# Attention front end: key products, rotation and squares moved ahead of the query ones, with the feature-map waits re-divided

A Trainium2 kernel in raw Bass, reviewed for correctness before it was run.

## The reference

~~~python
import numpy as np
import jax
import jax.numpy as jnp
def _softmax(x, axis=-1):
    return jax.nn.softmax(x, axis=axis)
def _gelu(x):
    return jax.nn.gelu(x, approximate=True)
def _silu(x):
    return jax.nn.silu(x)
def _sigmoid(x):
    return jax.nn.sigmoid(x)
def _layernorm(x, axis=-1, eps=1e-05):
    m = jnp.mean(x, axis=axis, keepdims=True)
    v = jnp.var(x, axis=axis, keepdims=True)
    return (x - m) / jnp.sqrt(v + eps)
def _scatter_add(tgt, idx, src, axis=0):
    return tgt.at[idx].add(src)
def _segment_sum(src, seg, n):
    return jax.ops.segment_sum(src, seg, n)
kernel_name = 'mk_sandwich_d2_jaxref_r8_ade8a8'
def setup_inputs(seed: int=0):
    np.random.seed(seed)
    _w = jnp.asarray
    def _L0_attn_setup():
        import math
        import jax, jax.numpy as jnp
        import numpy as np
        EPS = 1e-06
        NB_FEATURES = 32
        NUM_HEADS = 16
        def fwht(x):
            shape = x.shape
            P = shape[-1]
            h = 1
            while h < P:
                x = x.reshape(shape[:-1] + (-1, 2 * h))
                a, b = (x[..., :h], x[..., h:])
                x = jnp.concatenate([a + b, a - b], axis=-1).reshape(shape)
                h *= 2
            return x
        def apply_rope(q, k):
            C, H, L, D = q.shape
            dtype = q.dtype
            freqs = 10000.0 ** (-jnp.arange(0, D, 2, dtype=dtype) / D)
            pos = jnp.arange(L - 1, dtype=dtype)[:, None]
            ang = pos * freqs
            cos, sin = (jnp.cos(ang), jnp.sin(ang))
            def rot(t):
                ts = t[..., 1:, :]
                t1, t2 = (ts[..., 0::2], ts[..., 1::2])
                re = t1 * cos - t2 * sin
                im = t1 * sin + t2 * cos
                rs = jnp.stack([re, im], axis=-1).reshape(ts.shape)
                return jnp.concatenate([t[..., :1, :], rs], axis=-2)
            return (rot(q), rot(k))
        def sorf_phi(x, signs, scales, m):
            C, H, L, D = x.shape
            R, P = (signs.shape[1], signs.shape[-1])
            x_p = x if D == P else jnp.pad(x, ((0, 0), (0, 0), (0, 0), (0, P - D)))
            inv = 1.0 / math.sqrt(P)
            s1 = signs[None, :, :, 0, None, :]
            s2 = signs[None, :, :, 1, None, :]
            s3 = signs[None, :, :, 2, None, :]
            g = (scales * inv)[None, :, :, None, :]
            t = fwht(x_p[:, :, None, :, :] * s1) * inv
            t = fwht(t * s2) * inv
            t = fwht(t * s3) * inv
            block = t * g
            phi = block.transpose(0, 1, 3, 2, 4).reshape(C, H, L, R * P)[..., :m]
            x_norm_sq = jnp.sum(x * x, axis=-1, keepdims=True) / 2.0
            return jnp.exp(phi - x_norm_sq) / math.sqrt(m)
        key = jax.random.key(seed)
        ks = jax.random.split(key, 5)
        C, L, E = (4, 512, 128)
        H, D = (NUM_HEADS, 128 // NUM_HEADS)
        P = 64
        R = 4
        x = jax.random.normal(ks[0], (C, L, E), dtype=jnp.float32)
        w_qkv = jax.random.normal(ks[1], (3 * E, E), dtype=jnp.float32) / math.sqrt(E)
        w_out = jax.random.normal(ks[2], (E, E), dtype=jnp.float32) / math.sqrt(E)
        sorf_signs = (2.0 * jax.random.randint(ks[3], (H, R, 3, P), 0, 2) - 1.0).astype(jnp.float32)
        sorf_scales = jax.random.normal(ks[4], (H, R, P), dtype=jnp.float32)
        return {'x': x, 'w_qkv': w_qkv, 'w_out': w_out, 'sorf_signs': sorf_signs, 'sorf_scales': sorf_scales}
    _L0_attn_in = _L0_attn_setup()
    def _L0_ffn_setup():
        import jax, jax.numpy as jnp
        import numpy as np
        DIM = 128
        def _reference_tuple_inner(x, W_r, W_k, W_v, mu_r, mu_k):
            B, T, C = x.shape
            x_prev = jnp.concatenate([jnp.zeros((B, 1, C), x.dtype), x[:, :-1, :]], axis=1)
            xr = mu_r * x + (1.0 - mu_r) * x_prev
            xk = mu_k * x + (1.0 - mu_k) * x_prev
            r = jax.nn.sigmoid(jnp.einsum('btc,dc->btd', xr, W_r))
            k = jnp.einsum('btc,dc->btd', xk, W_k)
            k_act = jnp.square(jax.nn.relu(k))
            out = r * jnp.einsum('btc,dc->btd', k_act, W_v)
            new_state = x[:, -1, :]
            return (out, new_state)
        key = jax.random.key(seed)
        ks = jax.random.split(key, 6)
        B, T, C = (8, 256, DIM)
        x = jax.random.normal(ks[0], (B, T, C), dtype=jnp.float32)
        s = 1.0 / np.sqrt(C)
        W_r = jax.random.uniform(ks[1], (C, C), jnp.float32, -s, s)
        W_k = jax.random.uniform(ks[2], (C, C), jnp.float32, -s, s)
        W_v = jax.random.uniform(ks[3], (C, C), jnp.float32, -s, s)
        mu_r = jax.random.uniform(ks[4], (C,), jnp.float32)
        mu_k = jax.random.uniform(ks[5], (C,), jnp.float32)
        return {'x': x, 'W_r': W_r, 'W_k': W_k, 'W_v': W_v, 'mu_r': mu_r, 'mu_k': mu_k}
    _L0_ffn_in = _L0_ffn_setup()
    def _L1_attn_setup():
        import jax, jax.numpy as jnp
        import numpy as np
        key = jax.random.key(seed)
        k_u, k_wl, k_b, k_c = jax.random.split(key, 4)
        B_, T, D, N = (4, 512, 128, 32)
        u = jax.random.normal(k_u, (B_, T, D), dtype=jnp.float32)
        Wl = jax.random.normal(k_wl, (N, D), dtype=jnp.float32) * 0.02
        bl = jnp.full((N,), 2.0, dtype=jnp.float32)
        xav_b = 0.5 * np.sqrt(6.0 / (D + N))
        Wb = jax.random.uniform(k_b, (N, D), dtype=jnp.float32, minval=-xav_b, maxval=xav_b)
        xav_c = 0.5 * np.sqrt(6.0 / (N + D))
        Wc = jax.random.uniform(k_c, (D, N), dtype=jnp.float32, minval=-xav_c, maxval=xav_c)
        Dp = jnp.zeros((D,), dtype=jnp.float32)
        return {'u': u, 'Wl': Wl, 'bl': bl, 'Wb': Wb, 'Wc': Wc, 'Dp': Dp}
    _L1_attn_in = _L1_attn_setup()
    def _L1_ffn_setup():
        import jax, jax.numpy as jnp
        import numpy as np
        B, S, D = (1, 256, 128)
        E, K, F = (8, 2, 176)
        NS = 2
        SCALE = 2.5
        def _swiglu_mlp(x, wg, wu, wd):
            return jax.nn.silu(x @ wg) * (x @ wu) @ wd
        key = jax.random.key(seed)
        ks = jax.random.split(key, 8)
        s = 0.02
        return {'hidden_states': jax.random.normal(ks[0], (B, S, D), jnp.float32), 'gate_w': jax.random.normal(ks[1], (E, D), jnp.float32) * s, 'w_gate': jax.random.normal(ks[2], (E, D, F), jnp.float32) * s, 'w_up': jax.random.normal(ks[3], (E, D, F), jnp.float32) * s, 'w_down': jax.random.normal(ks[4], (E, F, D), jnp.float32) * s, 'sw_gate': jax.random.normal(ks[5], (D, F * NS), jnp.float32) * s, 'sw_up': jax.random.normal(ks[6], (D, F * NS), jnp.float32) * s, 'sw_down': jax.random.normal(ks[7], (F * NS, D), jnp.float32) * s}
    _L1_ffn_in = _L1_ffn_setup()
    _d = {'L0_attn_x': _L0_attn_in['x'], 'L0_attn_w_qkv': _L0_attn_in['w_qkv'], 'L0_attn_w_out': _L0_attn_in['w_out'], 'L0_attn_sorf_signs': _L0_attn_in['sorf_signs'], 'L0_attn_sorf_scales': _L0_attn_in['sorf_scales'], 'L0_ffn_W_r': _L0_ffn_in['W_r'], 'L0_ffn_W_k': _L0_ffn_in['W_k'], 'L0_ffn_W_v': _L0_ffn_in['W_v'], 'L0_ffn_mu_r': _L0_ffn_in['mu_r'], 'L0_ffn_mu_k': _L0_ffn_in['mu_k'], 'L1_attn_Wl': _L1_attn_in['Wl'], 'L1_attn_bl': _L1_attn_in['bl'], 'L1_attn_Wb': _L1_attn_in['Wb'], 'L1_attn_Wc': _L1_attn_in['Wc'], 'L1_attn_Dp': _L1_attn_in['Dp'], 'L1_ffn_gate_w': _L1_ffn_in['gate_w'], 'L1_ffn_w_gate': _L1_ffn_in['w_gate'], 'L1_ffn_w_up': _L1_ffn_in['w_up'], 'L1_ffn_w_down': _L1_ffn_in['w_down'], 'L1_ffn_sw_gate': _L1_ffn_in['sw_gate'], 'L1_ffn_sw_up': _L1_ffn_in['sw_up'], 'L1_ffn_sw_down': _L1_ffn_in['sw_down']}
    _x0 = _d['L0_attn_x']
    _d['L0_attn_x'] = jax.random.normal(jax.random.fold_in(jax.random.key(seed), 1), (8, 1024, 128), dtype=_x0.dtype)
    del _x0
    return _d
def reference(L0_attn_x, L0_attn_w_qkv, L0_attn_w_out, L0_attn_sorf_signs, L0_attn_sorf_scales, L0_ffn_W_r, L0_ffn_W_k, L0_ffn_W_v, L0_ffn_mu_r, L0_ffn_mu_k, L1_attn_Wl, L1_attn_bl, L1_attn_Wb, L1_attn_Wc, L1_attn_Dp, L1_ffn_gate_w, L1_ffn_w_gate, L1_ffn_w_up, L1_ffn_w_down, L1_ffn_sw_gate, L1_ffn_sw_up, L1_ffn_sw_down):
    def _L0_attn_ref(x, w_qkv, w_out, sorf_signs, sorf_scales):
        import math
        import jax, jax.numpy as jnp
        import numpy as np
        EPS = 1e-06
        NB_FEATURES = 32
        NUM_HEADS = 16
        def fwht(x):
            shape = x.shape
            P = shape[-1]
            h = 1
            while h < P:
                x = x.reshape(shape[:-1] + (-1, 2 * h))
                a, b = (x[..., :h], x[..., h:])
                x = jnp.concatenate([a + b, a - b], axis=-1).reshape(shape)
                h *= 2
            return x
        def apply_rope(q, k):
            C, H, L, D = q.shape
            dtype = q.dtype
            freqs = 10000.0 ** (-jnp.arange(0, D, 2, dtype=dtype) / D)
            pos = jnp.arange(L - 1, dtype=dtype)[:, None]
            ang = pos * freqs
            cos, sin = (jnp.cos(ang), jnp.sin(ang))
            def rot(t):
                ts = t[..., 1:, :]
                t1, t2 = (ts[..., 0::2], ts[..., 1::2])
                re = t1 * cos - t2 * sin
                im = t1 * sin + t2 * cos
                rs = jnp.stack([re, im], axis=-1).reshape(ts.shape)
                return jnp.concatenate([t[..., :1, :], rs], axis=-2)
            return (rot(q), rot(k))
        def sorf_phi(x, signs, scales, m):
            C, H, L, D = x.shape
            R, P = (signs.shape[1], signs.shape[-1])
            x_p = x if D == P else jnp.pad(x, ((0, 0), (0, 0), (0, 0), (0, P - D)))
            inv = 1.0 / math.sqrt(P)
            s1 = signs[None, :, :, 0, None, :]
            s2 = signs[None, :, :, 1, None, :]
            s3 = signs[None, :, :, 2, None, :]
            g = (scales * inv)[None, :, :, None, :]
            t = fwht(x_p[:, :, None, :, :] * s1) * inv
            t = fwht(t * s2) * inv
            t = fwht(t * s3) * inv
            block = t * g
            phi = block.transpose(0, 1, 3, 2, 4).reshape(C, H, L, R * P)[..., :m]
            x_norm_sq = jnp.sum(x * x, axis=-1, keepdims=True) / 2.0
            return jnp.exp(phi - x_norm_sq) / math.sqrt(m)
        C, L, E = x.shape
        H = NUM_HEADS
        D = E // H
        qkv = x @ w_qkv.T
        q, k, v = jnp.split(qkv, 3, axis=-1)
        to_heads = lambda t: t.reshape(C, L, H, D).transpose(0, 2, 1, 3)
        q, k, v = (to_heads(q), to_heads(k), to_heads(v))
        q, k = apply_rope(q, k)
        q_phi = sorf_phi(q, sorf_signs, sorf_scales, NB_FEATURES)
        k_phi = sorf_phi(k, sorf_signs, sorf_scales, NB_FEATURES)
        S = jnp.einsum('chlm,chld->chmd', k_phi, v)
        sum_k = jnp.sum(k_phi, axis=2)
        numer = jnp.einsum('chlm,chmd->chld', q_phi, S)
        denom = jnp.maximum(jnp.einsum('chlm,chm->chl', q_phi, sum_k), EPS)
        out_heads = numer / denom[..., None]
        out = out_heads.transpose(0, 2, 1, 3).reshape(C, L, E)
        return out @ w_out.T
    def _L0_ffn_ref(x, W_r, W_k, W_v, mu_r, mu_k):
        import jax, jax.numpy as jnp
        import numpy as np
        DIM = 128
        def _reference_tuple_inner(x, W_r, W_k, W_v, mu_r, mu_k):
            B, T, C = x.shape
            x_prev = jnp.concatenate([jnp.zeros((B, 1, C), x.dtype), x[:, :-1, :]], axis=1)
            xr = mu_r * x + (1.0 - mu_r) * x_prev
            xk = mu_k * x + (1.0 - mu_k) * x_prev
            r = jax.nn.sigmoid(jnp.einsum('btc,dc->btd', xr, W_r))
            k = jnp.einsum('btc,dc->btd', xk, W_k)
            k_act = jnp.square(jax.nn.relu(k))
            out = r * jnp.einsum('btc,dc->btd', k_act, W_v)
            new_state = x[:, -1, :]
            return (out, new_state)
        return _reference_tuple_inner(x, W_r, W_k, W_v, mu_r, mu_k)[0]
    def _L1_attn_ref(u, Wl, bl, Wb, Wc, Dp):
        import jax, jax.numpy as jnp
        import numpy as np
        lam = jax.nn.sigmoid(jnp.einsum('btd,nd->btn', u, Wl) + bl)
        Bu = jnp.einsum('btd,nd->btn', u, Wb)
        def step(h, inp):
            lam_t, bu_t = inp
            h = lam_t * h + bu_t
            return (h, h)
        h0 = jnp.zeros((u.shape[0], Wl.shape[0]), dtype=u.dtype)
        _, H = jax.lax.scan(step, h0, (jnp.swapaxes(lam, 0, 1), jnp.swapaxes(Bu, 0, 1)))
        H = jnp.swapaxes(H, 0, 1)
        y = jnp.einsum('btn,dn->btd', H, Wc) + u * Dp
        return y
    def _L1_ffn_ref(hidden_states, gate_w, w_gate, w_up, w_down, sw_gate, sw_up, sw_down):
        import jax, jax.numpy as jnp
        import numpy as np
        B, S, D = (1, 256, 128)
        E, K, F = (8, 2, 176)
        NS = 2
        SCALE = 2.5
        def _swiglu_mlp(x, wg, wu, wd):
            return jax.nn.silu(x @ wg) * (x @ wu) @ wd
        identity = hidden_states
        x = hidden_states.reshape(-1, hidden_states.shape[-1])
        T = x.shape[0]
        logits = x.astype(jnp.float32) @ gate_w.astype(jnp.float32).T
        scores = jax.nn.softmax(logits, axis=-1)
        topk_w, topk_i = jax.lax.top_k(scores, K)
        topk_w = topk_w / (topk_w.sum(-1, keepdims=True) + 1e-20) * SCALE
        combine = jnp.zeros((T, E), jnp.float32).at[jnp.arange(T)[:, None], topk_i].set(topk_w)
        g = jax.nn.silu(jnp.einsum('td,edf->etf', x, w_gate)) * jnp.einsum('td,edf->etf', x, w_up)
        expert_out = jnp.einsum('etf,efd->etd', g, w_down)
        y = jnp.einsum('te,etd->td', combine, expert_out).astype(x.dtype)
        y = y.reshape(identity.shape)
        return y + _swiglu_mlp(identity, sw_gate, sw_up, sw_down)
    x = L0_attn_x
    x = x + _layernorm(_L0_attn_ref(_layernorm(x, axis=-1), L0_attn_w_qkv, L0_attn_w_out, L0_attn_sorf_signs, L0_attn_sorf_scales), axis=-1)
    x = x + _layernorm(_L0_ffn_ref(_layernorm(x, axis=-1), L0_ffn_W_r, L0_ffn_W_k, L0_ffn_W_v, L0_ffn_mu_r, L0_ffn_mu_k), axis=-1)
    x = x + _layernorm(_L1_attn_ref(_layernorm(x, axis=-1), L1_attn_Wl, L1_attn_bl, L1_attn_Wb, L1_attn_Wc, L1_attn_Dp), axis=-1)
    x = x + _layernorm(_L1_ffn_ref(_layernorm(x, axis=-1), L1_ffn_gate_w, L1_ffn_w_gate, L1_ffn_w_up, L1_ffn_w_down, L1_ffn_sw_gate, L1_ffn_sw_up, L1_ffn_sw_down), axis=-1)
    return x
_drawn_inputs = setup_inputs
def setup_inputs(seed=0):
    import zlib
    import numpy as np
    out = dict(_drawn_inputs(seed))
    spreads = {'L1_attn_bl': (2.0, 0.2), 'L1_attn_Dp': (0.0, 0.1)}
    factors = {}
    for name, (base, spread) in spreads.items():
        noise = np.random.default_rng([zlib.crc32(name.encode()), seed]).standard_normal(out[name].shape)
        drawn = base * np.exp(spread * noise) if base else spread * noise
        out[name] = jnp.asarray(drawn.astype(out[name].dtype))
    for name, factor in factors.items():
        out[name] = (out[name] * factor).astype(out[name].dtype)
    return out
~~~

## The kernel before

This version passed the check below.

Parts that the change does not touch are left out, as marked.

~~~python
from contextlib import ExitStack
import numpy as np
import concourse.bass as bass
from concourse import mybir
F32 = mybir.dt.float32
F32R = mybir.dt.float32r
ALU = mybir.AluOpType
ACT = mybir.ActivationFunctionType
P = 128
B, L, D = 8, 1024, 128
TB = 512
TPB = TB // P
NB = B * L // TB
BPS = L // TB
H, DH = 16, 8
M = 32
PP = 64
HH = H // 2
GH = P // M
NG = H // GH
VW = DH + 1
NS = 32
E, F = 8, 176
SF = 352
EQ = P // E
JE = F // EQ
HF = E * F + SF
NJ = -(-HF // P)
LAST = HF - (NJ - 1) * P
LN_EPS = 1e-5
DEN_EPS = 1e-6
TOP_EPS = 1e-20
ROUTE_SCALE = 2.5
C_ID = 0
C_HAD = C_ID + P
C_M8 = C_HAD + PP
C_M4 = C_M8 + HH
C_COS = C_M4 + GH
C_SIN = C_COS + L
C_N = C_SIN + L
def rows(j):
    return P if j < NJ - 1 else LAST
def build(nc, x, wqkv, wout, consts, s1c, s23, scl, wr, wk, wv, mu, wlb, bl, wc, dp, gate, wg, wu, wd, out):
    ctx = ExitStack()
    with ctx:
        def sb(name, shape, dt=F32):
            return ctx.enter_context(nc.sbuf_tensor(name, shape, dt))
        def sem(name):
            return ctx.enter_context(nc.semaphore(name))
        banks = [ctx.enter_context(nc.psum_tensor(f"bank{i}", [P, TB], F32)) for i in range(8)]
# ... lines 51 to 122 left out
            dve.tensor_tensor(m[:, par, :, 0], s[:, :, 1], s[:, :, 4], ALU.add)
            dve.wait_ge(seen, 4 * b + 2)
            dve.scalar_tensor_tensor(out=m[:, par, :, 4], in0=m[:, par, :, 2], scalar=D / 4.0,
                                     in1=m[:, par, :, 2], op0=ALU.mult, op1=ALU.mult).then_inc(seen, 2)
            dve.wait_ge(seen, 4 * b + 4)
            dve.tensor_tensor(m[:, par, :, 1], m[:, par, :, 3], m[:, par, :, 4], ALU.add).then_inc(done, 1)
        def root(pool, ready, done, m, r, n, b, par, eps=LN_EPS):
            pool.wait_ge(ready, b + 1)
            pool.tensor_tensor(n[:, par, :], m[:, par, :, 0], mhalf[:, 0:TPB], ALU.mult).then_inc(done, 1)
            pool.tensor_scalar(r[:, par, 0, :], m[:, par, :, 1], 1.0 / D, eps, ALU.mult, ALU.add).then_inc(done, 1)
            pool.wait_ge(done, 4 * b + 2)
            pool.tensor_tensor(r[:, par, 1, :], r[:, par, 0, :], mhalf[:, 0:TPB], ALU.pow).then_inc(done, 1)
            pool.wait_ge(done, 4 * b + 3)
            pool.tensor_tensor(r[:, par, 2, :], n[:, par, :], r[:, par, 1, :], ALU.mult).then_inc(done, 1)
        LR, LC, LB, LQ, LK, LF = 1, 2, 3, 4, 5, 6
        na, nya, nb, nyb, ncx, nyc, nr, nx = (Norm(n) for n in ("na", "nya", "nb", "nyb", "nc", "nyc", "nr", "nx"))
        def stats(dve, n, b, par, src, seen, done, ready=None):
            if ready is not None:
                dve.wait_ge(ready, b + 1)
            for i in range(TPB):
                ins = dve.bn_stats(n.st[:, par, i, :], src(i))
            ins.then_inc(seen, 1)
            aggregate(dve, n.st, n.m, par, seen, done, b)
        def normalise(dve, ph, n, b, par, dst):
            dve.wait_ge(ph.rs, 4 * b + 4)
            after(dve, ph.tr, b)
            for i in range(TPB):
                ins = dve.tensor_scalar(dst[:, i, :], tile(xres, b, i), n.r[:, par, 1, i:i + 1],
                                        n.r[:, par, 2, i:i + 1], ALU.mult, ALU.add)
            ins.then_inc(ph.xn, 1)
        def transpose(pe, ph, b, src):
            pe.wait_ge(ph.xn, b + 1)
            for i in range(TPB):
                ins = pe.transpose(banks[0][:, i * P:(i + 1) * P], src[:, i, :], ident)
            ins.then_inc(ph.tr, 1)
        def apply(act, ph, n, b, par, y, dst):
            act.wait_ge(ph.yrs, 4 * b + 4)
            after(act, ph.xa, b)
            for i in range(TPB):
                ins = act.activation(dst[:, i * P:(i + 1) * P], y[:, i * P:(i + 1) * P], ACT.Identity,
                                     scale=n.r[:, par, 1, i:i + 1], bias=n.r[:, par, 2, i:i + 1])
            ins.then_inc(ph.tmp, 1)
        p_seen, d_seen = sem("p_seen"), sem("d_seen")
        def add_residual(pool, ph, b, src):
            pool.wait_ge(ph.tmp, b + 1)
            pool.nop().then_inc(p_seen, 1)
            pool.tensor_tensor(blk(xres, b), blk(xres, b), src[:, :], ALU.add).then_inc(ph.xa, 1)
        wqkv_sb = sb("wqkv_sb", [P, 5 * D])
        xna = sb("xna", [P, TPB, D])
        xta = sb("xta", [P, TB])
        cat_q = sb("cat_q", [P, 2, 2, TB])
        cat_k = sb("cat_k", [P, 2, TB])
        rot = sb("rot", [P, 2, TB])
        vals = sb("vals", [P, TPB, H, VW])
        kphi = sb("kphi", [P, 2, H * M])
        qphi = sb("qphi", [P, 2, TB])
        s_even = sb("s_even", [P, H * VW])
        s_all = sb("s_all", [P, H * VW])
        sbd = sb("sbd", [P, NG, GH, VW])
        den = sb("den", [P, 2, TPB, HH])
        rden = sb("rden", [P, 2, TPB, HH])
        o_sb = sb("o_sb", [P, TPB, H, DH])
        ot_sb = sb("ot_sb", [P, TB])
        ya = sb("ya", [P, TB])
        tmpa = sb("tmpa", [P, TB])
        a_q, a_qs = sem("a_q"), sem("a_qs")
        a_rot = sem("a_rot")
        a_catr = sem("a_catr")
        a_cats = sem("a_cats")
        a_vp, a_v = sem("a_vp"), sem("a_v")
        a_ones = sem("a_ones")
        a_fk, a_ek = sem("a_fk"), sem("a_ek")
        a_s = sem("a_s")
        a_sum = sem("a_sum")
        a_state = sem("a_state")
        a_fq, a_eq = sem("a_fq"), sem("a_eq")
        a_o = sem("a_o")
        a_den = sem("a_den")
        a_on = sem("a_on")
        a_ot, a_ots = sem("a_ot"), sem("a_ots")
        a_yc = sem("a_yc")
        OW = HH * VW
        def a_front_pe(pe, b):
            after(pe, a_ots, blocks(b - LF + LQ + 1))
            if isinstance(b, int):
                after(pe, a_v, b)
            transpose(pe, A, b, xna)
        def a_products_pe(pe, b, n):
            if n == 0:
                pe.wait_ge(A.xt, b + 1)
                after(pe, b_kr, blocks(b - LF + LB + 1))
                after(pe, c_th, blocks(b - LF + LC + 1))
                if isinstance(b, int):
                    after(pe, a_rot, 4 * b)
            else:
                pe.wait_ge(a_rot, 4 * b + 2)
            pe.matmul(banks[5][:, :], wqkv_sb[:, 2 * n * D:(2 * n + 1) * D], xta[:, :],
                      start=True, stop=True).then_inc(a_q, 1)
            pe.matmul(banks[6][:, :], wqkv_sb[:, (2 * n + 1) * D:(2 * n + 2) * D], xta[:, :],
                      start=True, stop=True).then_inc(a_qs, 1)
        def a_values_pe(pe, b):
            after(pe, r_xl, blocks(b - LF + LR + 1))
            for i in range(TPB):
                ins = pe.matmul(banks[0][:, i * P:(i + 1) * P], xta[:, i * P:(i + 1) * P],
                                wqkv_sb[:, 4 * D:5 * D], start=True, stop=True)
            ins.then_inc(a_vp, 1)
        def a_bank_pe(pe, i, bank):
            if bank == 5:
                after(pe, b_kr, blocks(i + LB))
            elif bank == 6:
                after(pe, c_yc, blocks(i + LC))
            elif bank == 7:
                after(pe, Bp.y, blocks(i + LB))
                if isinstance(i, int):
                    after(pe, a_yc, blocks(i + LQ))
        def a_keys_pe(pe, b, steps):
            for i in steps:
                if i < 2:
                    a_bank_pe(pe, b - LK, 5 + i)
                if i == 0:
                    pe.wait_ge(a_cats, 2 * b + 2)
                if i < TPB:
                    if i >= 2:
                        pe.wait_ge(a_ek, TPB * b + i - 1)
                    for h in range(2):
                        ins = pe.matmul(banks[5 + i % 2][:, h * HH * M:(h + 1) * HH * M],
                                        cat_k[:, h, i * P:(i + 1) * P], feat[:, h, :, :], start=True, stop=True)
                    ins.then_inc(a_fk, 1)
                if i >= 2:
                    a_state_pe(pe, b, i - 2)
            if TPB in steps:
                a_state_pe(pe, b, TPB - 1)
        def a_state_pe(pe, b, i):
            if i == 0:
                a_bank_pe(pe, b - LK, 7)
                pe.wait_ge(a_v, b + 1)
            pe.wait_ge(a_ek, TPB * b + i + 1)
            for g in range(NG):
                ins = pe.matmul(banks[7][:, g * GH * VW:(g + 1) * GH * VW],
                                kphi[:, i % 2, g * P:(g + 1) * P], vals[:, i, g * GH:(g + 1) * GH, :],
                                start=(i == 0 and g == 0), stop=True, skip_group_check=True)
            ins.then_inc(a_s, 1)
        def a_query_pe(pe, b, par, steps):
            def features(g):
                if g < 2:
                    after(pe, a_ek, TPB * blocks(b - LQ + LK + 1))
                else:
                    pe.wait_ge(a_eq, NG * b + g - 1)
                pe.matmul(banks[5 + g % 2][:, :], feat[:, g // 2, (g % 2) * GH:(g % 2 + 1) * GH, :],
                          cat_q[:, par, g // 2, :], start=True, stop=True).then_inc(a_fq, 1)
            def outputs(g):
                pe.wait_ge(a_eq, NG * b + g + 1)
                if g == 0:
                    pe.wait_ge(a_state, blocks(b + 2))
                elif g == 2:
                    after(pe, x_cw, blocks(b - LQ + 1))
                    if isinstance(b, int):
                        after(pe, a_v, blocks(b - LQ + LF))
                        after(pe, Bp.xt, blocks(b - LQ + LB + 1))
                        after(pe, C.xt, blocks(b - LQ + LC + 1))
                bank = banks[7] if g < 2 else banks[0]
                for i in range(TPB):
                    c = i * OW + g % 2 * GH * VW
                    ins = pe.matmul(bank[:, c:c + GH * VW], qphi[:, g % 2, i * P:(i + 1) * P], sbd[:, g, :, :],
                                    start=True, stop=True)
                ins.then_inc(a_o, 1)
            for g in steps:
                if isinstance(b, int) and b - LQ + LK >= NB:
                    if g < 2:
                        a_bank_pe(pe, b - LQ, 5 + g)
                    if g == 1:
                        a_bank_pe(pe, b - LQ, 7)
                if g < NG:
                    features(g)
                if g >= 1:
                    outputs(g - 1)
        def a_back_pe(pe, b):
            pe.wait_ge(a_on, 2 * b + 2)
            for i in range(TPB):
                ins = pe.transpose(banks[0][:, i * P:(i + 1) * P],
                                   o_sb[:, i, :, :].rearrange("p h d -> p (h d)"), ident)
            ins.then_inc(a_ot, 1)
        def a_out_pe(pe, b):
            pe.wait_ge(a_ots, b + 1)
            if isinstance(b, int) and b == 0:
                pe.wait_ge(s_wA, 4 * 16)
            for i in range(TPB):
                ins = pe.matmul(banks[7][:, i * P:(i + 1) * P], ot_sb[:, i * P:(i + 1) * P], wout_sb[:, :],
                                start=True, stop=True)
            ins.then_inc(A.y, 1)
        def a_cat_dve(dve, b, par, n):
            pos = par * TB
            if isinstance(b, int) and b == 0 and n == 0:
                dve.wait_ge(s_rope, 16)
            dve.wait_ge(a_q, 2 * b + n + 1)
            after(dve, a_catr, 2 * b + n)
            dve.tensor_tensor(rot[:, 0, :], banks[5][:, :], cst[:, C_COS + pos:C_COS + pos + TB],
                              ALU.mult).then_inc(a_rot, 1)
            dve.wait_ge(a_qs, 2 * b + n + 1)
            dve.tensor_tensor(rot[:, 1, :], banks[6][:, :], cst[:, C_SIN + pos:C_SIN + pos + TB],
                              ALU.mult).then_inc(a_rot, 1)
            dve.wait_ge(a_rot, 4 * b + 2 * n + 2)
            if n == 0:
                after(dve, a_fq, NG * (b - 1))
            else:
                after(dve, a_fk, TPB * b)
            for h in range(2):
                dst = cat_k[0:PP, h, :] if n else cat_q[0:PP, par, h, :]
                ins = dve.tensor_tensor(dst, rot[h * PP:(h + 1) * PP, 0, :], rot[h * PP:(h + 1) * PP, 1, :],
                                        ALU.add)
            ins.then_inc(a_catr, 1)
        def a_state_dve(dve, b, par):
            dve.wait_ge(a_s, TPB * (b + 1))
            if par == 0:
                dve.tensor_copy(s_even[:, :], banks[7][:, 0:H * VW]).then_inc(a_state, 1)
                return
            dve.wait_ge(a_state, b)
            dve.tensor_tensor(s_all[:, :], banks[7][:, 0:H * VW], s_even[:, :], ALU.add).then_inc(a_sum, 2)
            dve.wait_ge(a_sum, b + 1)
            after(dve, a_o, NG * (b - 1))
            dve.tensor_tensor(sbd[:, :, :, :], s_all[:, :].rearrange("p (g h v) -> p g h v", g=NG, h=GH),
                              cst[:, C_M4:C_M4 + GH].unsqueeze(1).unsqueeze(3).broadcast_to([P, NG, GH, VW]),
                              ALU.mult).then_inc(a_state, 1)
        def a_divide_dve(dve, b, n):
            v = banks[0 if n else 7][:, 0:TPB * OW].rearrange("p (t h v) -> p t h v", t=TPB, h=HH)
            dve.wait_ge(a_o, NG * b + 2 * n + 2)
            dve.tensor_scalar(den[:, n, :, :], v[:, :, :, DH], DEN_EPS, None, ALU.max).then_inc(a_den, 1)
            dve.wait_ge(a_den, 4 * b + 2 * n + 1)
            dve.reciprocal(rden[:, n, :, :], den[:, n, :, :]).then_inc(a_den, 1)
            dve.wait_ge(a_den, 4 * b + 2 * n + 2)
            after(dve, a_ot, b)
            dve.tensor_tensor(o_sb[:, :, n * HH:(n + 1) * HH, :], v[:, :, :, 0:DH],
                              rden[:, n, :, :].unsqueeze(3).broadcast_to([P, TPB, HH, DH]),
                              ALU.mult).then_inc(a_on, 1)
        def a_xt_act(act, b):
            act.wait_ge(A.tr, b + 1)
            after(act, a_vp, b)
            act.activation(xta[:, :], banks[0][:, :], ACT.Copy).then_inc(A.xt, 1)
        def a_squares_q_act(act, b, par):
            act.wait_ge(a_catr, 2 * b + 1)
            for h in range(2):
                ins = act.activation(cat_q[PP:P, par, h, :], cat_q[0:PP, par, h, :], ACT.Square)
            ins.then_inc(a_cats, 1)
        def a_squares_k_act(act, b):
            act.wait_ge(a_catr, 2 * b + 2)
            for h in range(2):
                ins = act.activation(cat_k[PP:P, h, :], cat_k[0:PP, h, :], ACT.Square)
            ins.then_inc(a_cats, 1)
        def a_values_act(act, b):
            act.wait_ge(a_vp, b + 1)
            after(act, a_s, TPB * b)
            act.activation(vals[:, :, :, 0:DH].rearrange("p t h v -> p (t h) v"),
                           banks[0][:, :].rearrange("p (t h v) -> p (t h) v", t=TPB, h=H),
                           ACT.Copy).then_inc(a_v, 1)
        def a_keys_act(act, b, tiles):
            for i in tiles:
                act.wait_ge(a_fk, TPB * b + i + 1)
                after(act, a_s, TPB * b + i - 1)
                act.activation(kphi[:, i % 2, :], banks[5 + i % 2][:, :], ACT.Exp).then_inc(a_ek, 1)
        def a_query_act(act, b, groups):
            for g in groups:
                act.wait_ge(a_fq, NG * b + g + 1)
                after(act, a_o, NG * b + g - 1)
                act.activation(qphi[:, g % 2, :], banks[5 + g % 2][:, :], ACT.Exp).then_inc(a_eq, 1)
        def a_back_act(act, b):
            act.wait_ge(a_ot, b + 1)
            after(act, A.y, b)
            act.activation(ot_sb[:, :], banks[0][:, :], ACT.Copy).then_inc(a_ots, 1)
        def a_y_act(act, b):
            act.wait_ge(A.y, b + 1)
            after(act, A.tmp, b)
            act.activation(ya[:, :], banks[7][:, :], ACT.Copy).then_inc(a_yc, 1)
        def b_front_pe(pe, b):
            after(pe, r_sub, 2 * blocks(b - LB + LR))
            if isinstance(b, int):
                after(pe, a_v, blocks(b - LB + LF))
                if b == 0:
                    pe.wait_ge(s_wB, 4 * 16)
            transpose(pe, Bp, b, xnb)
        def c_front_pe(pe, b):
            after(pe, Bp.xt, blocks(b - LC + LB + 1))
            if isinstance(b, int):
                after(pe, r_sub, 2 * blocks(b - LC + LR))
                if b == 0:
                    pe.wait_ge(s_wC, 5 * 16)
            transpose(pe, C, b, xnc)
        def r_front_pe(pe, b):
            after(pe, A.xt, blocks(b - LR + LF + 1))
            if isinstance(b, int):
                after(pe, a_ots, blocks(b - LR + LQ + 1))
                after(pe, x_cw, blocks(b - LR + 1))
                after(pe, Bp.xt, blocks(b - LR + LB + 1))
                after(pe, C.xt, blocks(b - LR + LC + 1))
            transpose(pe, R, b, xnr)
        xnb = sb("xnb", [P, TPB, D])
        xs = sb("xs", [P, 2, TB + 1])
        dx = sb("dx", [P, TB])
        xr, xk = sb("xr", [P, TB]), sb("xk", [P, TB])
        kact = sb("kact", [P, TB])
        rgate = sb("rgate", [P, TB])
        yb = sb("yb", [P, TB])
        tmpb = sb("tmpb", [P, TB])
        b_x0 = sem("b_x0")
        b_zero = sem("b_zero")
        b_dx, b_xr, b_xk = sem("b_dx"), sem("b_xr"), sem("b_xk")
        b_k, b_r, b_v = sem("b_k"), sem("b_r"), sem("b_v")
        b_kr, b_ka, b_rg = sem("b_kr"), sem("b_ka"), sem("b_rg")
        def b_stats_dve(dve, b, par):
            dve.wait_ge(A.xa, b + 1)
            dve.nop().then_inc(d_seen, 1)
            stats(dve, nb, b, par, lambda i: tile(xres, b, i), Bp.bn, Bp.mv)
        def b_shift_act(act, b, par):
            act.wait_ge(Bp.tr, b + 1)
            after(act, b_xk, b - 1)
            act.activation(xs[:, par, 1:TB + 1], banks[0][:, :], ACT.Copy).then_inc(Bp.xt, 1)
            if par:
                act.wait_ge(Bp.xt, b)
                act.activation(xs[:, 1, 0:1], xs[:, 0, TB:TB + 1], ACT.Copy).then_inc(b_x0, 2)
        def b_mix_dve(dve, b, par):
            dve.wait_ge(Bp.xt, b + 1)
            if par:
                dve.wait_ge(b_x0, b + 1)
            after(dve, b_xk, b)
            dve.tensor_tensor(dx[:, :], xs[:, par, 1:TB + 1], xs[:, par, 0:TB], ALU.subtract).then_inc(b_dx, 1)
            dve.wait_ge(b_dx, b + 1)
            after(dve, b_r, b)
            after(dve, b_k, b)
            dve.scalar_tensor_tensor(out=xr[:, :], in0=dx[:, :], scalar=mu_sb[:, 0:1],
                                     in1=xs[:, par, 0:TB], op0=ALU.mult, op1=ALU.add).then_inc(b_xr, 1)
            dve.scalar_tensor_tensor(out=xk[:, :], in0=dx[:, :], scalar=mu_sb[:, 1:2],
                                     in1=xs[:, par, 0:TB], op0=ALU.mult, op1=ALU.add).then_inc(b_xk, 1)
        def b_in_pe(pe, b):
            pe.wait_ge(b_xr, b + 1)
# ... lines 456 to 640 left out
        ORDER = list(range(JE, NJ)) + list(range(JE))
        LAG = 2
# ... lines 643 to 693 left out
        def x_chunk_dve(dve, b, k):
# ... lines 695 to 698 left out
            if j < JE:
                after(dve, x_gc, JE * b + j - 1 if j >= 2 else JE * b)
                dst = gu[0:m, j % 2, :]
            else:
                if isinstance(b, int) and b == 0:
                    dve.wait_ge(s_wsplit, 4)
                after(dve, x_d, NJ * b)
                dst = gc[0:m, k, :]
            dve.tensor_tensor(dst, up_bank(k)[0:m, :], sil[0:m, k % 2, :], ALU.mult).then_inc(x_gu, 1)
        def x_chunk_pool(pool, b, par, k):
            j = ORDER[k]
# ... lines 710 to 730 left out
                for k in range(-1, NJ):
                    if k >= 0 and (loop or 0 <= i < NB):
                        chunk(i, par, k)
                    for slot, lag, step in pieces:
                        if slot == k and (loop or 0 <= i + lag < NB):
                            step(i + lag, (par + lag) % 2)
            start, stop = 2, (NB - LF) // 2 * 2
            for i in range(-LF, start):
                iteration(i, i % 2)
            with eng.Fori(start // 2, stop // 2) as s:
                iteration(s * 2, 0)
                iteration(s * 2 + 1, 1)
            for i in range(stop, NB + 1):
                iteration(i, i % 2)
        block = ctx.enter_context(nc.Block())
        @block.sync
        def _(sp):
            def load_x(b0, b1, done):
                sp.dma_start(xres[:, b0 * TB:b1 * TB].rearrange("p (c t d) -> p (c t) d", c=b1 - b0, t=TPB),
                             x[b0:b1].rearrange("c (t p) d -> p (c t) d", p=P)).then_inc(done, 16)
            load_x(0, 1, s_x[0])
            sp.dma_start(cst[:, 0:C_COS], consts[:, 0:C_COS]).then_inc(s_cst, 16)
            sp.dma_start(wqkv_sb[:, :], wqkv).then_inc(s_cst, 16)
            sp.dma_start(cst[:, C_COS:C_N], consts[:, C_COS:C_N]).then_inc(s_rope, 16)
            sp.dma_start(s23_sb[:, :, :], s23).then_inc(s_wA, 16)
            sp.dma_start(s1_sb[:, :], s1c).then_inc(s_wA, 16)
            sp.dma_start(scl_sb[:, :, :], scl).then_inc(s_wA, 16)
            load_x(1, 2, s_x[1])
            sp.dma_start(wout_sb[:, :], wout).then_inc(s_wA, 16)
            load_x(2, NB, s_x[2])
            for dst, src in ((wr_sb, wr), (wk_sb, wk), (wv_sb, wv), (mu_sb, mu)):
                sp.dma_start(dst[:, :], src).then_inc(s_wB, 16)
            for dst, src in ((wlb_sb, wlb), (bl_sb, bl), (wc_sb, wc), (dp_sb, dp), (gate_sb, gate)):
                sp.dma_start(dst[:, :], src).then_inc(s_wC, 16)
            sp.dma_start(wstage[:, :], wg).then_inc(s_w1, 16)
            sp.dma_start(wd_sb[:, 0:NJ - 1, :], wd[0:(NJ - 1) * P, :].rearrange("(j p) d -> p j d", p=P)).then_inc(s_w3, 16)
            sp.dma_start(wd_sb[0:LAST, NJ - 1, :], wd[(NJ - 1) * P:HF, :]).then_inc(s_w3, 16)
            sp.wait_ge(s_wsplit, 2)
            sp.dma_start(wstage[:, :], wu).then_inc(s_w2, 16)
            with sp.Fori(0, NB) as b:
                sp.wait_ge(X.xa, b + 1)
                sp.dma_start(out[bass.ds(b, 1), :, :].rearrange("c (t p) d -> p (c t) d", p=P),
                             blk(xres, b).rearrange("p (t d) -> p t d", t=TPB)).then_inc(s_out, 16)
            sp.wait_ge(s_out, 16 * NB)
        @block.gpsimd
        def _(pool):
            pool.memset(mhalf[:, :], -0.5).then_inc(s_prep, 1)
            pool.memset(vals[:, :, :, DH:VW], 1.0).then_inc(a_ones, 1)
            pool.wait_ge(s_prep, 1)
            pool.memset(xs[:, 0, 0:1], 0.0).then_inc(b_zero, 1)
            together(pool, lambda b, par, k: x_chunk_pool(pool, b, par, k), [
                (-1, LF, lambda b, p: root(pool, A.mv, A.rs, na.m, na.r, na.n, b, p) if early(b, LF - LQ) else None),
                (-1, LB, lambda b, p: None if early(b, LB) else root(pool, Bp.mv, Bp.rs, nb.m, nb.r, nb.n, b, p)),
                (-1, LC, lambda b, p: root(pool, C.mv, C.rs, ncx.m, ncx.r, ncx.n, b, p)),
                (-1, LF, lambda b, p: None if early(b, LF - LQ) else root(pool, A.mv, A.rs, na.m, na.r, na.n, b, p)),
                (0, LR, lambda b, p: root(pool, R.mv, R.rs, nr.m, nr.r, nr.n, b, p)),
                (1, LC, lambda b, p: c_skip_pool(pool, b)),
                (2, -1, lambda b, p: root(pool, X.ymv, X.yrs, nx.m, nx.r, nx.n, b, p)),
                (3, LQ, lambda b, p: root(pool, A.ymv, A.yrs, nya.m, nya.r, nya.n, b, p)),
                (4, -1, lambda b, p: add_residual(pool, X, b, tmpx)),
                (5, LQ, lambda b, p: add_residual(pool, A, b, tmpa)),
                (7, LB, lambda b, p: root(pool, Bp.ymv, Bp.yrs, nyb.m, nyb.r, nyb.n, b, p, 4 * LN_EPS)),
                (8, LC, lambda b, p: root(pool, C.ymv, C.yrs, nyc.m, nyc.r, nyc.n, b, p)),
                (8, LB + 1, lambda b, p: root(pool, Bp.mv, Bp.rs, nb.m, nb.r, nb.n, b, p) if early(b, LB) else None),
                (9, LB, lambda b, p: add_residual(pool, Bp, b, tmpb)),
                (10, LC, lambda b, p: add_residual(pool, C, b, tmpc)),
            ])
        @block.scalar
        def _(act):
            act.wait_ge(a_ones, 1)
            together(act, lambda b, par, k: x_chunk_act(act, b, k), [
                (-1, 0, lambda b, p: r_exp_act(act, b)),
                (-1, LK, lambda b, p: a_keys_act(act, b, range(2 if early(b, LK) else 0, TPB))),
                (-1, LB, lambda b, p: b_shift_act(act, b, p)),
                (-1, LQ, lambda b, p: a_query_act(act, b, range(0, 1))),
                (-1, LC, lambda b, p: c_front_act(act, b)),
                (-1, LQ, lambda b, p: a_query_act(act, b, range(1, 3))),
                (-1, 0, lambda b, p: None if late(b) else r_weights_act(act, b, p)),
                (-1, LQ, lambda b, p: a_query_act(act, b, range(3, NG))),
                (-1, 0, lambda b, p: act.activation(warm[:, :], mhalf[:, 0:1], ACT.Silu)),
                (0, -1, lambda b, p: x_y_act(act, b)),
                (0, LB, lambda b, p: b_key_act(act, b)),
                (0, LC, lambda b, p: c_gates_act(act, b)),
                (1, 0, lambda b, p: r_weights_act(act, b, p) if late(b) else None),
                (1, LQ, lambda b, p: a_back_act(act, b)),
                (2, LF, lambda b, p: a_xt_act(act, b)),
                (3, LQ, lambda b, p: a_y_act(act, b)),
                (3, -1, lambda b, p: apply(act, X, nx, b, p, yx, tmpx)),
                (4, LF, lambda b, p: a_squares_q_act(act, b, p)),
                (5, LR, lambda b, p: r_hi_act(act, b, p)),
                (5, LB, lambda b, p: b_gate_act(act, b)),
                (5, LQ, lambda b, p: apply(act, A, nya, b, p, ya, tmpa)),
                (6, LF, lambda b, p: a_squares_k_act(act, b)),
                (6, LF, lambda b, p: a_values_act(act, b)),
                (8, LF, lambda b, p: a_keys_act(act, b, range(2 if early(b, LF - 1) else 0))),
                (8, LB, lambda b, p: apply(act, Bp, nyb, b, p, yb, tmpb)),
                (9, LC, lambda b, p: apply(act, C, nyc, b, p, yc, tmpc)),
            ])
        @block.tensor
        def _(pe):
            pe.wait_ge(s_cst, 32)
            def sorf_map(b):
                if not isinstance(b, int) or b > 0:
                    return
                for n in range(2):
                    pe.wait_ge(s_sorf_v, n + 1)
                    if n == 0:
                        pe.matmul(banks[1][0:PP, 0:P], had, sorf_a[:, :, :], start=True, stop=True).then_inc(s_sorf_p, 1)
                    else:
                        for h in range(2):
                            ins = pe.matmul(banks[2][0:PP, h * M:(h + 1) * M],
                                            sorf_b[:, h * HH:(h + 1) * HH, :].rearrange("p h d -> p (h d)"),
                                            had[:, 0:M], start=True, stop=True)
                        ins.then_inc(s_sorf_p, 1)
            def feature_weights(b):
                if isinstance(b, int) and b == 0:
                    pe.wait_ge(s_sorf_v, 6)
            def chunk(b, par, k):
                if isinstance(b, int) and b == 0 and k == 0:
                    pe.wait_ge(s_w3, 2 * 16)
                x_hidden_pe(pe, b, par, k)
                if k >= LAG:
                    x_down_pe(pe, b, k - LAG)
            def tail(b):
                for k in range(NJ - LAG, NJ):
                    x_down_pe(pe, b, k)
            together(pe, chunk, [
                (-1, LK, lambda b, p: feature_weights(b)),
                (-1, LK, lambda b, p: a_keys_pe(pe, b, range(0, 2))),
                (-1, -1, lambda b, p: tail(b)),
                (-1, LK, lambda b, p: a_keys_pe(pe, b, range(2, TPB))),
                (-1, LB, lambda b, p: b_front_pe(pe, b)),
                (-1, LK, lambda b, p: a_keys_pe(pe, b, range(TPB, TPB + 1))),
                (-1, LQ, lambda b, p: a_query_pe(pe, b, p, range(0, 1))),
                (-1, LC, lambda b, p: c_front_pe(pe, b)),
                (-1, LQ, lambda b, p: a_query_pe(pe, b, p, range(1, 3))),
                (-1, 0, lambda b, p: None if late(b) else r_weights_pe(pe, b)),
                (-1, LQ, lambda b, p: a_query_pe(pe, b, p, range(3, NG + 1))),
                (0, LB, lambda b, p: b_key_pe(pe, b)),
                (0, LC, lambda b, p: c_in_pe(pe, b)),
                (1, 0, lambda b, p: r_weights_pe(pe, b) if late(b) else None),
                (1, LQ, lambda b, p: a_back_pe(pe, b)),
                (2, LF, lambda b, p: a_front_pe(pe, b)),
                (2, LF, lambda b, p: sorf_map(b)),
                (2, LQ, lambda b, p: a_out_pe(pe, b)),
                (3, LF, lambda b, p: a_products_pe(pe, b, 0)),
                (4, LR, lambda b, p: r_front_pe(pe, b)),
                (4, LB, lambda b, p: b_in_pe(pe, b)),
                (5, LF, lambda b, p: a_products_pe(pe, b, 1)),
                (6, LF, lambda b, p: a_values_pe(pe, b)),
                (6, LB, lambda b, p: b_value_pe(pe, b)),
                (7, LC, lambda b, p: c_out_pe(pe, b, p)),
                (8, LR, lambda b, p: r_logits_pe(pe, b, p)),
            ])
        @block.vector
        def _(dve):
            dve.wait_ge(s_cst, 32)
            dve.wait_ge(b_zero, 1)
            def sorf_map(b):
                if not isinstance(b, int) or b > 0:
                    return
                dve.wait_ge(s_wA, 4 * 16)
                dve.tensor_tensor(sorf_a[:, :, :], had[:, 0:DH].unsqueeze(1).broadcast_to([PP, H, DH]),
                                  s23_sb[:, 0, :].unsqueeze(2).broadcast_to([PP, H, DH]), ALU.mult).then_inc(s_sorf_v, 1)
                dve.wait_ge(s_sorf_p, 1)
                dve.tensor_tensor(sorf_b[:, :, :], banks[1][0:PP, 0:P].rearrange("p (h d) -> p h d", h=H),
                                  s23_sb[:, 1, :].unsqueeze(2).broadcast_to([PP, H, DH]), ALU.mult).then_inc(s_sorf_v, 1)
                dve.wait_ge(s_sorf_p, 2)
                for h in range(2):
                    ins = dve.tensor_scalar(sorf_c[:, h, :], banks[2][0:PP, h * M:(h + 1) * M], s1_sb[:, h:h + 1],
                                            1.0 / PP ** 2, ALU.mult, ALU.mult)
                ins.then_inc(s_sorf_v, 1)
                dve.wait_ge(s_sorf_v, 3)
                dve.tensor_tensor(sorf_d[:, :, :], sorf_c[:, :, :], scl_sb[:, :, :], ALU.mult).then_inc(s_sorf_v, 1)
                dve.wait_ge(s_sorf_v, 4)
                m8 = cst[:, C_M8:C_M8 + HH]
                for h in range(2):
                    ins = dve.tensor_tensor(feat[0:PP, h, :, :], sorf_d[:, h, :].unsqueeze(1).broadcast_to([PP, HH, M]),
                                            m8[0:PP].unsqueeze(2).broadcast_to([PP, HH, M]), ALU.mult)
                ins.then_inc(s_sorf_v, 1)
                for h in range(2):
# ... lines 912 to 992 left out
def kernel(L0_attn_x, L0_attn_w_qkv, L0_attn_w_out, L0_attn_sorf_signs, L0_attn_sorf_scales, L0_ffn_W_r, L0_ffn_W_k,
# ... lines 994 to 1026 left out
    args = [nc.dram_tensor(n, a.shape, F32, kind="ExternalInput").ap() for n, a in arrays.items()]
    args.append(nc.dram_tensor("out", (NB, TB, D), F32, kind="ExternalOutput").ap())
# ... lines 1029 to 1032 left out
~~~

## The change

The attention front end computes two projection pairs per block through banks 5 and 6, rotates them into `cat_q` and `cat_k`, and squares them for the exponential feature map. The key features are consumed one iteration earlier than the query features, so this version computes the key pair first and the query pair second. The key feature matmuls then wait only for the first `a_cats` increment of their block, and the query features take their own wait for the second. The goal is to start the key features sooner and take the query squares off their path.

~~~diff
--- before.py
+++ after.py
@@ -207,19 +207,20 @@
             if isinstance(b, int):
                 after(pe, a_v, b)
             transpose(pe, A, b, xna)
         def a_products_pe(pe, b, n):
+            m = 2 - 2 * n
             if n == 0:
                 pe.wait_ge(A.xt, b + 1)
                 after(pe, b_kr, blocks(b - LF + LB + 1))
                 after(pe, c_th, blocks(b - LF + LC + 1))
                 if isinstance(b, int):
                     after(pe, a_rot, 4 * b)
             else:
                 pe.wait_ge(a_rot, 4 * b + 2)
-            pe.matmul(banks[5][:, :], wqkv_sb[:, 2 * n * D:(2 * n + 1) * D], xta[:, :],
+            pe.matmul(banks[5][:, :], wqkv_sb[:, m * D:(m + 1) * D], xta[:, :],
                       start=True, stop=True).then_inc(a_q, 1)
-            pe.matmul(banks[6][:, :], wqkv_sb[:, (2 * n + 1) * D:(2 * n + 2) * D], xta[:, :],
+            pe.matmul(banks[6][:, :], wqkv_sb[:, (m + 1) * D:(m + 2) * D], xta[:, :],
                       start=True, stop=True).then_inc(a_qs, 1)
         def a_values_pe(pe, b):
             after(pe, r_xl, blocks(b - LF + LR + 1))
             for i in range(TPB):
@@ -239,9 +240,9 @@
             for i in steps:
                 if i < 2:
                     a_bank_pe(pe, b - LK, 5 + i)
                 if i == 0:
-                    pe.wait_ge(a_cats, 2 * b + 2)
+                    pe.wait_ge(a_cats, 2 * b + 1)
                 if i < TPB:
                     if i >= 2:
                         pe.wait_ge(a_ek, TPB * b + i - 1)
                     for h in range(2):
@@ -263,8 +264,10 @@
                                 start=(i == 0 and g == 0), stop=True, skip_group_check=True)
             ins.then_inc(a_s, 1)
         def a_query_pe(pe, b, par, steps):
             def features(g):
+                if g == 0:
+                    pe.wait_ge(a_cats, 2 * b + 2)
                 if g < 2:
                     after(pe, a_ek, TPB * blocks(b - LQ + LK + 1))
                 else:
                     pe.wait_ge(a_eq, NG * b + g - 1)
@@ -321,14 +324,14 @@
             dve.wait_ge(a_qs, 2 * b + n + 1)
             dve.tensor_tensor(rot[:, 1, :], banks[6][:, :], cst[:, C_SIN + pos:C_SIN + pos + TB],
                               ALU.mult).then_inc(a_rot, 1)
             dve.wait_ge(a_rot, 4 * b + 2 * n + 2)
-            if n == 0:
+            if n == 1:
                 after(dve, a_fq, NG * (b - 1))
             else:
                 after(dve, a_fk, TPB * b)
             for h in range(2):
-                dst = cat_k[0:PP, h, :] if n else cat_q[0:PP, par, h, :]
+                dst = cat_q[0:PP, par, h, :] if n else cat_k[0:PP, h, :]
                 ins = dve.tensor_tensor(dst, rot[h * PP:(h + 1) * PP, 0, :], rot[h * PP:(h + 1) * PP, 1, :],
                                         ALU.add)
             ins.then_inc(a_catr, 1)
         def a_state_dve(dve, b, par):
@@ -358,14 +361,14 @@
             act.wait_ge(A.tr, b + 1)
             after(act, a_vp, b)
             act.activation(xta[:, :], banks[0][:, :], ACT.Copy).then_inc(A.xt, 1)
         def a_squares_q_act(act, b, par):
-            act.wait_ge(a_catr, 2 * b + 1)
+            act.wait_ge(a_catr, 2 * b + 2)
             for h in range(2):
                 ins = act.activation(cat_q[PP:P, par, h, :], cat_q[0:PP, par, h, :], ACT.Square)
             ins.then_inc(a_cats, 1)
         def a_squares_k_act(act, b):
-            act.wait_ge(a_catr, 2 * b + 2)
+            act.wait_ge(a_catr, 2 * b + 1)
             for h in range(2):
                 ins = act.activation(cat_k[PP:P, h, :], cat_k[0:PP, h, :], ACT.Square)
             ins.then_inc(a_cats, 1)
         def a_values_act(act, b):
@@ -815,13 +818,13 @@
                 (1, LQ, lambda b, p: a_back_act(act, b)),
                 (2, LF, lambda b, p: a_xt_act(act, b)),
                 (3, LQ, lambda b, p: a_y_act(act, b)),
                 (3, -1, lambda b, p: apply(act, X, nx, b, p, yx, tmpx)),
-                (4, LF, lambda b, p: a_squares_q_act(act, b, p)),
+                (4, LF, lambda b, p: a_squares_k_act(act, b)),
                 (5, LR, lambda b, p: r_hi_act(act, b, p)),
                 (5, LB, lambda b, p: b_gate_act(act, b)),
                 (5, LQ, lambda b, p: apply(act, A, nya, b, p, ya, tmpa)),
-                (6, LF, lambda b, p: a_squares_k_act(act, b)),
+                (6, LF, lambda b, p: a_squares_q_act(act, b, p)),
                 (6, LF, lambda b, p: a_values_act(act, b)),
                 (8, LF, lambda b, p: a_keys_act(act, b, range(2 if early(b, LF - 1) else 0))),
                 (8, LB, lambda b, p: apply(act, Bp, nyb, b, p, yb, tmpb)),
                 (9, LC, lambda b, p: apply(act, C, nyc, b, p, yc, tmpc)),
~~~

## The check

The check is the build for the chip, then a run in the instruction-level simulator with its race detector on. The run must end, and the outputs must be finite and agree with the reference within bounds. The ways it can end:

A. it passes
B. a data race: two accesses to the same memory (SBUF, PSUM or DRAM) that nothing orders, a PSUM bank conflict among them
C. a semaphore race: a wait that different increments can meet, or an increment or clear that is not ordered with a wait and can change what the wait sees
D. deadlock or hang: instructions wait on each other for ever, whether the build finds the cycle, the simulator stops, or the run times out
E. NaN or inf turns up in an output or on the way
F. wrong values: finite, but they differ from the reference by more than the check allows
G. a read of memory that was never written or still holds another tile's data, or an access out of bounds
H. the build refuses the kernel: no space, an operand or instruction that the hardware rules do not allow, or a check of the builder such as low-precision accumulation
I. the chip stops the program with an error

## The review, before the run

**Operand selection.** `m = 2 - 2 * n` gives columns 2D..4D (the key pair) for n=0 and 0..2D (the query pair) for n=1. `a_cat_dve` sends n=0 to `cat_k` and n=1 to `cat_q`. The two agree, and the values are right.

**Counts on `a_catr` and `a_cats`.** VectorE raises `a_catr` to 2b+1 after the key add and 2b+2 after the query add. `a_squares_k_act` waits for 2b+1 and `a_squares_q_act` for 2b+2. The ScalarE list has key squares at slot 4 and query squares at slot 6, so `a_cats` 2b+1 means keys and 2b+2 means queries. ScalarE alone increments it, in order, so no wait is ambiguous.

**Reuse of `cat_k` and `cat_q`.**
- The key add waits `after(dve, a_fk, TPB * b)`, which covers block b-1's feature matmuls. PE issues those at slot -1 of the same iteration, before `a_products_pe(b, 0)`, so no cycle forms.
- The query add waits `a_fq` at NG*(b-1), which is right for two parities.
- `features(0)` now waits `a_cats` 2b+2. Features 1 to 3 follow it on PE.

**Banks 5 and 6, between the query rotation and the key features.** This place deserves the least trust. For block b:
- PE writes the query products into banks 5 and 6 at slot 5 of iteration b-6.
- VectorE reads them in the two `rot` multiplies of n=1, which raise `a_rot` to 4b+3 and 4b+4.
- At the head of iteration b-5, `a_keys_pe` overwrites the banks with `pe.matmul(banks[5 + i % 2]...`: bank 5 for tile 0, bank 6 for tile 1.

Before the change, `a_cats` 2b+2 implied `a_catr` 2b+2, and so `a_rot` 4b+4. One wait thus protected both `cat_k` and the two banks.

Now `pe.wait_ge(a_cats, 2 * b + 1)` implies only `a_catr` 2b+1 and `a_rot` 4b+2. That covers the first pair's reads and leaves out both reads of the second pair.

Other candidates to order the two:
- `a_bank_pe` for bank 5 waits on `b_kr`, and for bank 6 on `c_yc`. With b=0 the iteration is -5, so `blocks(-2)` and `blocks(-3)` name no completed block.
- `feature_weights(0)` waits `s_sorf_v` 6. PE's `sorf_map` sits before the products in PE order and needs VectorE's `sorf_map`, so those increments precede `a_cat_dve` on VectorE.
- `a_values_pe` waits only `r_xl`, empty at this point.
- The `a_rot` wait at 4*b in `a_products_pe` concerns the previous block, and the one at 4b+2 stops before the query reads.
- In the main loop, the MoE chunks probably make PE wait on later VectorE work through `x_gu`. Iterations -6 to -1 run no chunks.

So for blocks 0, 1 and 2 at least, nothing orders the key-feature write of bank 5 after VectorE's read of the query product. The same holds for bank 6 at tile 1.

In time, PE still has the bank 6 product and four value matmuls to run, so the read may often finish first. That is luck, not an edge, and a detector that follows semaphores should report it. The PSUM page of the Trainium skill says a TensorE write and a VectorE read of one bank and quadrant are not arbitrated by the hardware.

**Other checks.** `rot` is guarded by `a_catr` 2b+n. Shapes, dtypes, allocations and feature numerics are unchanged. No new cycle appears: the query wait at iteration b-4 needs only work from iteration b-6.

The repair is a PE wait on `a_rot` 4b+3 before tile 0 and 4b+4 before tile 1, keeping `a_cats` at 2b+1.

Chances: A 13%, B 78%, C 2%, D 3%, E 0.5%, F 2%, G 0.5%, H 0.5%, I 0.5%.

Forecast: B

## The result

The version failed with a data race.

~~~text
PsumBankConflict: PSUM bank conflict (core 0): PE WRITE(bank5) and the earlier DVE READ(bank5) both use PSUM bank 5, partitions 0-31, and nothing orders them: the earlier instruction is DVE instruction #27 and engine PE is only synchronized with DVE instructions through #26. Two engines may not access one 2048-byte PSUM bank within the same 32-partition quadrant at the same time, reads included and whether or not their bytes overlap (here partitions 0-127 on DVE and 0-127 on PE): the bank is one single-ported RAM per partition and the hardware does not arbitrate. On trn2 the NEFF runs to completion and NRT reports TRAINIUM_NC_ERROR_TYPE_PSUM_COLLISION (NRT_EXEC_COMPLETED_WITH_ERR, code 1004), a colliding read can return corrupted data and a colliding Activation or DVE write is mostly dropped; measured for every pairing of a PE write, an Activation read or write and a DVE read or write in one block, clean across quadrants and across banks. Order the two with a semaphore wait, or put them on different banks. (neuron-cc's scheduler fences such pairs, in a pass concourse does not run; Tile serializes the accesses to each PSUM bank.)
Prior Instruction I-6571 : DVE TensorTensor wait:S[a_catr]>=1 out=[dt.float32@rot_set:[[1024, 128], [1, 512]]] in=[dt.float32@bank5_set:[[512, 128], [1, 512]], dt.float32@cst_set+204:[[2252, 128], [1, 512]]] op=AluOpType.mult  update:S[a_rot]++1
Current Instruction I-2903 :  PE Matmult wait:S[a_cats]>=1 out=[dt.float32@bank5_set:[[512, 128], [1, 256]]] in=[dt.float32@feat_set:[[512, 128], [1, 256]], dt.float32@cat_k_set:[[1024, 128], [1, 128]]] start_tensor_calc=True stop_tensor_calc=True tile_size=(128, 128) tile_position=(0, 0) 
~~~

## The repair

A later version passed the same check. Against the failing version:

~~~diff
--- before.py
+++ after.py
@@ -223,19 +223,21 @@
                       start=True, stop=True).then_inc(a_qs, 1)
         def a_values_pe(pe, b):
             after(pe, r_xl, blocks(b - LF + LR + 1))
             for i in range(TPB):
                 ins = pe.matmul(banks[0][:, i * P:(i + 1) * P], xta[:, i * P:(i + 1) * P],
                                 wqkv_sb[:, 4 * D:5 * D], start=True, stop=True)
             ins.then_inc(a_vp, 1)
         def a_bank_pe(pe, i, bank):
             if bank == 5:
-                after(pe, b_kr, blocks(i + LB))
+                after(pe, a_rot, 4 * blocks(i + LF))
+                if isinstance(i, int):
+                    after(pe, b_kr, blocks(i + LB))
             elif bank == 6:
                 after(pe, c_yc, blocks(i + LC))
             elif bank == 7:
                 after(pe, Bp.y, blocks(i + LB))
                 if isinstance(i, int):
                     after(pe, a_yc, blocks(i + LQ))
         def a_keys_pe(pe, b, steps):
             for i in steps:
                 if i < 2:
~~~

## Why

The fault lies in one changed line, `pe.wait_ge(a_cats, 2 * b + 1)` in `a_keys_pe`, taken together with the new order of the two product pairs.

Both pairs go through banks 5 and 6. For each block PE writes the first pair, VectorE reads it in the two `rot` multiplies, PE writes the second pair, and VectorE reads that. `a_keys_pe` then writes the same banks with `pe.matmul(banks[5 + i % 2][:, h * HH * M:(h + 1) * HH * M],`.

Before the change the wait was `2 * b + 2`. That value came from squares that waited for `a_catr` at `2 * b + 2`, and VectorE raises that only after `a_rot` has reached `4 * b + 4`. The one wait covered `cat_k` and also both readings of the second pair. After the change, `2 * b + 1` leads back to `a_catr` `2 * b + 1` and `a_rot` `4 * b + 2`, which is the first pair only.

The message fits block 0.
- The VectorE instruction waits for `a_catr` at 1. In `after(dve, a_catr, 2 * b + n)` that is b=0, n=1.
- It reads bank 5 and `cst` at offset 204. `C_COS` is 128 + 64 + 8 + 4 = 204. It is therefore the cosine multiply of the query pair, the one that raises `a_rot` to 3.
- The PE instruction waits for `a_cats` at 1 and writes 256 columns from the start of bank 5. That is tile 0, h=0 of the key features of block 0.
- PE is synchronized with VectorE only through #26, one instruction short of #27. This agrees with a chain that ends at the key adds.

No other wait closes the gap there. With b=0 the call is `a_bank_pe(pe, -5, 5)`, and `blocks(i + LB)` is `blocks(-2)`.

The repair adds `after(pe, a_rot, 4 * blocks(i + LF))` to the bank 5 branch. From `a_keys_pe`, `i` is `b - LK`, so `i + LF` is b + 1 and the wait is for `a_rot` at 4b + 4. Both query readings raise `a_rot` on their own completion and only VectorE raises it, so the count has one meaning. PE issues tile 1 after tile 0, so bank 6 is covered as well. This is a true order between reader and writer. The added wait asks for neither the query add nor the query squares.

Putting `b_kr` under `if isinstance(i, int):` is not part of the cure. In the loop that wait repeats a count PE has already waited for: `a_products_pe` for block b asks for `blocks(b - LF + LB + 1)`, which is `blocks(b - 2)`, and `a_keys_pe` one iteration later asks for `blocks(b - LK + LB)`, the same. The drain iterations keep the wait.

The evidence does not settle how many blocks were exposed, because later waits through left-out code may order some of them. Bank 6 at tile 1 has the same gap by the code, but the run stopped at bank 5. The bodies of `blocks` and `after` are left out; the passing run agrees with `blocks` being capped at `NB`.

## On a chip

It could do harm on a chip: the PSUM page of the Trainium skill states that a TensorE write and a VectorE read overlapping in one bank and quadrant raise an unarbitrated collision error (status 1004) and that colliding reads mostly return wrong data. By the code, a PE write that came wholly before the read would instead feed key features into the query rotation. Nothing shown tells whether the two would meet in time, since PE still has the bank 6 product and four value matmuls to issue after the bank 5 product.

## The review in hindsight

The review was right, on the bank and pair of instructions the tool names. The deciding step was asking what the old wait had implied beyond its name: "One wait thus protected both `cat_k` and the two banks." It then reduced the new wait to `a_rot` 4b+2 and went through the other waits with block 0's numbers, down to `blocks(-2)`.

One point rested on code left out. The review says the increments up to `s_sorf_v` 6 precede `a_cat_dve` on VectorE. The visible lines show this for the first five increments; the sixth is out of sight. The tool's "only synchronized with DVE instructions through #26" bears the conclusion out.

Its proposed repair, `a_rot` 4b+3 before tile 0 and 4b+4 before tile 1, is slightly finer than the one that passed, which waits once for 4b+4. The finer form is not run.

## What to carry to other kernels

When a wait is lowered or moved, list everything the old value implied through the chain of engines, not only the buffer it is named after. A semaphore for an SBUF buffer may also have been the only guard of a PSUM bank used upstream. When the order of two producers through a shared bank is swapped, look again for the last reader of the bank and check that the next writer waits for that reader. Do the check with the numbers of the first blocks, where waits on earlier blocks can be empty.
